# A change to a kernel

A Trainium2 kernel in raw Bass. Each change is traced through the code before it is run; then its result is given, and at the end why.

## The inputs

From the reference program:

~~~python
kernel_name = 'mk_cond_resid_d2_seqx_r2_08221c'
_drawn_inputs = setup_inputs
def setup_inputs(seed: int=0):
    np.random.seed(seed)
    _w = jnp.asarray
    def _rec_inputs():
        import jax
        import jax.numpy as jnp
        _rk = jax.random.key(seed)
        x = -0.0003929 + 0.9999 * jax.random.normal(jax.random.fold_in(_rk, 1), (4, 1024, 1024), jnp.float32)
        _lenS = 1024 - jax.random.randint(jax.random.fold_in(_rk, 7), (4,), 0, max(1, 1024 // 4) + 1, jnp.int32)
        _lenS2 = 1024 - jax.random.randint(jax.random.fold_in(_rk, 8), (4,), 0, max(1, 1024 // 4) + 1, jnp.int32)
        cond_2048 = 0.00782532 + 1.00527 * jax.random.normal(jax.random.fold_in(_rk, 11), (4, 1024), jnp.float32)
        return (x, cond_2048)
    x, cond_2048 = _rec_inputs()
    def _L0_cond_setup():
        import jax, jax.numpy as jnp
        import numpy as np
        HEADS = 16
        EPS = 1e-06
        def _rms_norm(x, g):
            xf = x.astype(jnp.float32)
            y = xf * jax.lax.rsqrt(jnp.mean(xf * xf, axis=-1, keepdims=True) + EPS)
            return y.astype(x.dtype) * g
        key = jax.random.key(seed)
        ks = jax.random.split(key, 6)
        b, n, dim, emb_dim = (4, 1024, 1024, 1024)
        d_head = dim // HEADS
        return {'x': jax.random.normal(ks[0], (b, n, dim), jnp.float32), 'emb': jax.random.normal(ks[1], (b, 1, emb_dim), jnp.float32), 'W_emb': jax.random.normal(ks[2], (emb_dim, 2 * dim), jnp.float32) * emb_dim ** (-0.5), 'b_emb': jnp.zeros((2 * dim,), jnp.float32), 'g_norm': jnp.ones((dim,), jnp.float32), 'W_qkv': jax.random.normal(ks[3], (dim, 3 * dim), jnp.float32) * dim ** (-0.5), 'g_q': jnp.ones((d_head,), jnp.float32), 'g_k': jnp.ones((d_head,), jnp.float32), 'W_out': jax.random.normal(ks[4], (dim, dim), jnp.float32) * dim ** (-0.5)}
    _L0_cond_all = _L0_cond_setup()
    _L0_cond_in = {k: v for k, v in _L0_cond_all.items() if k in ('W_emb', 'b_emb', 'g_norm', 'W_qkv', 'g_q', 'g_k', 'W_out')}
    del _L0_cond_all
    def _L1_cond_setup():
        import jax, jax.numpy as jnp
        import numpy as np
        key = jax.random.key(seed)
        k1, k2, k3 = jax.random.split(key, 3)
        B, L, D, K = (4, 2048, 1024, 4)
        x = jax.random.normal(k1, (B, L, D), dtype=jnp.float32)
        w = jax.random.normal(k2, (K, 1, D), dtype=jnp.float32) * 0.1
        b = jax.random.normal(k3, (D,), dtype=jnp.float32) * 0.1
        return {'x': x, 'w': w, 'b': b}
    _L1_cond_all = _L1_cond_setup()
    _L1_cond_in = {k: v for k, v in _L1_cond_all.items() if k in ('b',)}
    del _L1_cond_all
    return {'x': x, 'cond_2048': cond_2048, 'L0_cond_W_emb': _L0_cond_in['W_emb'], 'L0_cond_b_emb': _L0_cond_in['b_emb'], 'L0_cond_g_norm': _L0_cond_in['g_norm'], 'L0_cond_W_qkv': _L0_cond_in['W_qkv'], 'L0_cond_g_q': _L0_cond_in['g_q'], 'L0_cond_g_k': _L0_cond_in['g_k'], 'L0_cond_W_out': _L0_cond_in['W_out'], 'L1_cond_b': _L1_cond_in['b']}
def setup_inputs(seed=0):
    import zlib
    import numpy as np
    out = dict(_drawn_inputs(seed))
    spreads = {'L0_cond_b_emb': (0.0, 0.1),
     'L0_cond_g_norm': (1.0, 0.578),
     'L0_cond_g_q': (1.0, 0.6),
     'L0_cond_g_k': (1.0, 0.6)}
    factors = {}
    for name, (base, spread) in spreads.items():
        noise = np.random.default_rng([zlib.crc32(name.encode()), seed]).standard_normal(out[name].shape)
        drawn = base * np.exp(spread * noise) if base else spread * noise
        out[name] = jnp.asarray(drawn.astype(out[name].dtype))
    for name, factor in factors.items():
        out[name] = (out[name] * factor).astype(out[name].dtype)
    return out
~~~

## The kernel

This version passes the check below. Parts that the changes do not touch are left out, as marked.

~~~python
from contextlib import ExitStack
import numpy as np
import concourse.bass as bass
from concourse import mybir
P = 128
F32 = mybir.dt.float32
F16 = mybir.dt.float16
U32 = mybir.dt.uint32
I32 = mybir.dt.int32
ALU = mybir.AluOpType
ACT = mybir.ActivationFunctionType
AX = mybir.AxisListType
RMAX = bass.bass_isa.ReduceOp.max
EPS = 1e-6
DH = 64
# ... lines 16 to 18 left out
QKV_DOWN = 2.0 ** -16
# ... lines 20 to 23 left out
def need(eng, sem, count):
    if isinstance(count, int) and count <= 0:
        return
    eng.wait_ge(sem, count)
def dims(x, W_qkv):
    B, N, D = x.shape
    K = D // P
    assert N == D and K == 8 and B >= 3 and W_qkv.shape == (D, 3 * D)
    return B, N, D, K
def bass_cond_attention_conv(nc, x, cond, W_emb, b_emb, g_norm, W_qkv, g_q, g_k, W_out, b_conv, out):
    B, N, D, K = dims(x, W_qkv)
    U = B * K
    with ExitStack() as ctx:
        def sb(name, shape, dt):
            return ctx.enter_context(nc.sbuf_tensor(name, shape, dt))
        const = dict(
            eye32=sb("eye32", [P, P], F32), eye16=sb("eye16", [P, P], F16),
# ... lines 41 to 45 left out
            carry=sb("carry", [P, U], F32),
            g_qk=sb("g_qk", [P, DH], F32),
            l_scale=sb("l_scale", [P, 1], F32),
            taps=sb("taps", [P, B, K], F32), conv_b=sb("conv_b", [P, K], F32),
# ... lines 50 to 53 left out
        o_dram = nc.dram_tensor("o_dram", [B * (K // 2) * K, P, 4 * P], F16, kind="Internal").ap()
# ... lines 55 to 57 left out
def prepare(nc, const, w_dram, mod_dram, x, cond, W_emb, b_emb, g_norm, W_qkv, g_q, g_k, W_out, b_conv):
    B, N, D, K = dims(x, W_qkv)
    NE = 2 * D // 512
    rows = B * K + 4 * K
    row_embb, row_g, row_cb = B * K, B * K + 2 * K, B * K + 3 * K
    with ExitStack() as ctx:
# ... lines 64 to 67 left out
        def sem(name):
            return ctx.enter_context(nc.semaphore(name))
# ... lines 70 to 169 left out
            nc.gpsimd.tensor_copy(const["eye16"][:], const["eye32"][:]).then_inc(eyed, 1)
# ... lines 171 to 175 left out
        def _(act):
            act.wait_ge(wo_scaled, 1)
            for c in range(K):
                nc.scalar.activation(const["wo"][:, c, 0, :], wo_raw[:, c, :], ACT.Copy,
                                     scale=wo_top[:, 3:4]).then_inc(wo_hi, 1)
            for c in range(K):
# ... lines 182 to 184 left out
                for j in range(3):
                    nc.scalar.activation(by_head(c, 0, j), raw_by_head(c, j), ACT.Copy,
                                         scale=wq_inv[:, c:c + 1]).then_inc(wq_hi, 1)
# ... lines 188 to 193 left out
            nc.tensor.transpose(ps_s[:, 0:rows], small[:], const["eye32"][0:rows, 0:rows]).then_inc(small_t, 1)
# ... lines 195 to 211 left out
        def _(v):
# ... lines 213 to 221 left out
            nc.vector.tensor_copy(smallT[:], ps_s[:, 0:rows]).then_inc(small_c, 1)
# ... lines 223 to 308 left out
            step(nc.vector.tensor_copy(const["taps"][:], smallT[:, 0:B * K].rearrange("p (b c) -> p b c", c=K)))
            step(nc.vector.tensor_scalar(const["taps"][:, B - 1, :], const["taps"][:, B - 1, :], 1.0, None, ALU.add))
            step(nc.vector.tensor_copy(const["conv_b"][:], smallT[:, row_cb:rows]))
def main(nc, const, w_dram, mod_dram, xn_dram, o_dram, x, W_qkv, out):
    B, N, D, K = dims(x, W_qkv)
    U = B * K
    NS = 2 * K
    HN = N // 2
    KH = K // 2
    NG = K // 2
    QG = 2 * P
    TAPS = B
    H = TAPS - 1
    INV_UP = 2.0 ** 22
    x_t = x.rearrange("b n d -> (b n) d")
    out_t = out.rearrange("b n d -> (b n) d")
    with ExitStack() as ctx:
# ... lines 326 to 329 left out
        def sem(name):
            return ctx.enter_context(nc.semaphore(name))
        w_sb = sb("w_sb", [P, K, 2, 6 * DH], F16)
        xn_sb = sb("xn_sb", [P, K, 2 * K, P], F16)
        stage = sb("stage", [P, 2, 2 * KH, 3 * DH], F32)
        x_in = sb("x_in", [P, D], F32)
# ... lines 336 to 345 left out
        oT = sb("oT", [P, QG], F32)
        oT_pair = sb("oT_pair", [P, 2, QG], F16)
        oT_in = sb("oT_in", [P, K, 2, QG], F16)
        xr = sb("xr", [P, 2, HN], F32)
        eye_x = sb("eye_x", [P, P], F32)
        one = sb("one", [P, 1], F32)
        y_now = sb("y_now", [P, 2], F32)
        yT = sb("yT", [P, 4, H + QG], F32)
        ends = sb("ends", [P, K, H], F32)
        acc = sb("acc", [P, 4, QG], F32)
        pair = sb("pair", [P, 2, D], F16)
        pairT = sb("pairT", [P, 2 * K, P], F16)
        rows = sb("rows", [P, 2, D], F32)
# ... lines 359 to 364 left out
        scores = psum("scores", [P, 2, N], F32)
        values = psum("values", [P, 512], F32)
        proj = psum("proj", [P, 2, 512], F32)
        misc = psum("misc", [P, 512], F32)
        gate = sem("gate")
        w_in = [sem(f"w_in{i}") for i in range(4)]
        xn_in = [sem(f"xn_in{i}") for i in range(K)]
# ... lines 372 to 378 left out
        x_mod = sem("x_mod")
        x_hi = sem("x_hi")
        x_lo = sem("x_lo")
        xT_in = sem("xT_in")
        x_st = sem("x_st")
        qkv_mm = sem("qkv_mm")
        qkv_ev = sem("qkv_ev")
        h_sq = sem("h_sq")
        h_ss = sem("h_ss")
# ... lines 388 to 391 left out
        h_lo = sem("h_lo")
        v_hi = sem("v_hi")
        v_lo = sem("v_lo")
        h_tr = sem("h_tr")
        h_ev = sem("h_ev")
# ... lines 397 to 400 left out
        exp_done = sem("exp_done")
# ... lines 402 to 413 left out
        o_hi = sem("o_hi")
        o_low = sem("o_low")
        o_st = sem("o_st")
# ... lines 417 to 423 stand in the diff
        op_mm = sem("op_mm")
        y_ev = sem("y_ev")
        halo = sem("halo")
        cv = sem("cv")
# ... lines 428 to 433 stand in the diff
            ((1, 3, 4), (2, 0, 4), (3, 0, 1)),
            ((3, 1, 4), (4, 0, 4)),
            ((5, 0, 4), (6, 0, 2)),
# ... lines 437 to 439 left out
        def in_units(unit, eng, load_rows=None):
            for u in range(U):
                if load_rows and u % K == 0 and u // K + 1 < B:
                    load_rows(u // K + 1)
# ... lines 444 to 457 stand in the diff
            return isinstance(u, int)
        @block.sync
        def _(sp):
# ... lines 461 to 467 left out
            def load_x(v):
                need(sp, x_lo, v)
                passed()
                sp.wait_ge(h_ss, 2 * (v - K) + 2)
                passed()
                sp.dma_start(x_in[:], x_t[bass.ds(v * P, P), :]).then_inc(x_ld, 16)
            def transpose_x(v, pair_, xT_, done):
                sp.wait_ge(x_lo, v + 1)
                passed()
                sp.dma_start_transpose(xT_, pair_.rearrange("p a n -> p (a n)")).then_inc(done, 16)
            def store_xn(v):
# ... lines 479 to 482 left out
                sp.dma_start(xn_dram[bass.ds(v - K, 1)].rearrange("a p n -> (a p) n"),
                             pairT[:].rearrange("p c n -> p (c n)")).then_inc(x_st, 16)
            def keep_xn(v):
                sp.wait_ge(xn_in[K - 1], 16 * (v // K + 1))
                sp.wait_ge(xT_in, 16 * (v - K))
                sp.sem_inc(xT_in, 16)
                sp.wait_ge(x_st, 16 * (v - K))
                sp.sem_inc(x_st, 16)
# ... lines 491 to 497 left out
            def load_xn(b, t):
                sp.wait_ge(qkv_mm, K * (b * K - 1) + t + 1)
                sp.wait_ge(x_st, 16 * ((b - 1) * K + t + 1))
                sp.dma_start(xn_sb[:, t].rearrange("p c n -> p (c n)"), xn_dram[(b - 1) * K + t]
                             ).then_inc(xn_in[t], 16)
# ... lines 503 to 509 left out
            def store_o(u, g):
                sp.wait_ge(o_low, NG * u + g + 1)
                passed()
                sp.dma_start(o_dram[bass.ds((u // K) * (NG * K) + g * K + u % K, 1)].rearrange("a p n -> (a p) n"),
                             oT_pair[:].rearrange("p s n -> p (s n)")).then_inc(o_st, 16)
            def load_oT(T):
                need(sp, op_mm, 2 * T)
                passed()
                sp.wait_ge(o_st, 16 * (NG * (T + K - 1) + 2))
                passed()
                sp.dma_start(oT_in[:].rearrange("p c s n -> p c (s n)"),
                             o_dram[bass.ds(T * (K // 2), K)].rearrange("c p n -> p c n")).then_inc(oT_ld, 16)
            def x_block(T, par):
                return x_t[bass.ds((T - par) * P, QG), par * HN:(par + 1) * HN].rearrange("(a p) n -> p a n", p=P)
            def load_xr(T, par):
                need(sp, op_mm, 2 * T)
                passed()
                sp.dma_start(xr[:], x_block(T, par)).then_inc(xr_ld, 16)
            def store_out(T, par, hh):
                sp.wait_ge(f_ev, 2 * T + hh + 1)
# ... lines 530 to 548 stand in the diff
                batch_ends = static(u) and u // K + 1 < B
                direct = batch_ends and u % K == K - 1
# ... lines 551 to 565 stand in the diff
                    if p == 1:
                        if begun:
                            store_o(u - 1, 2)
                        if outs and not last:
                            load_xr(T, par)
                    if p == 2:
                        if xs and direct:
                            transpose_x(v, pair, xn_sb[:, K - 1], xn_in[K - 1])
                        elif xs:
                            if begun:
                                sp.wait_ge(x_st, 16 * u)
                                passed()
                            transpose_x(v, pair, pairT[:], xT_in)
                    if p == 3:
                        if fins:
                            store_out(T - 1, 1 - par, 0)
                        if begun:
                            store_o(u - 1, 3)
                        if xs and direct:
                            keep_xn(v)
                        elif xs:
# ... lines 587 to 598 stand in the diff
                    if p == 6:
                        if xs and not (static(u) and v + 1 >= U):
                            load_x(v + 1)
                        if more:
                            load_w(w + 1, 2)
# ... lines 604 to 610 stand in the diff
            for v in range(K):
                sp.dma_start(first_x[v], x_t[v * P:(v + 1) * P, :]).then_inc(first_x_ld[v], 16)
                if v == 0:
# ... lines 614 to 616 left out
            for v in range(K):
                transpose_x(v, first_pair[v % 4], xn_sb[:, v], xn_in[v])
            for i in range(4):
                load_w(1, i)
            load_x(K)
# ... lines 622 to 645 stand in the diff
                need(pe, exp_done, slot(u, 2 * p))
                if p == 0:
                    pe.wait_ge(h_ev, 3 * u + 2)
                    pe.wait_ge(k_ev, u + 1)
                if p == KH:
                    pe.wait_ge(h_ev, 3 * u + 3)
# ... lines 652 to 661 left out
            def attend(u, g, par, part):
                n = NG * u + g
                if part == 0:
                    pe.wait_ge(inv_ev, n + 1)
                    if g == 0:
                        pe.wait_ge(v_lo, 2 * u + 2)
                    for i in range(4):
                        pe.wait_ge(pT_in[4 * (g % 2) + i], 16 * (2 * u + g // 2 + 1))
                for c in range(part * KH, (part + 1) * KH):
                    for i, j in ((0, 0), (1, 0), (0, 1)):
                        for h in range(2):
                            first = 4 * (g % 2) + h
# ... lines 674 to 690 left out
            def project(w, t, q0, q1, fins=None):
                if q0 == 0:
# ... lines 693 to 695 left out
                    if fins is not None and t < 2:
                        pe.wait_ge(y_ev, 2 * fins + t + 1)
                    if static(w) and w % K == 0:
                        pe.wait_ge(xn_in[t], 16 * (w // K + 1))
# ... lines 700 to 705 left out
                if q1 == 4:
                    last.then_inc(qkv_mm, 1)
            def stacks(w, hf, j, bank, free):
                pe.wait_ge(h_hi, 2 * w + hf + 1)
                pe.wait_ge(h_lo, 2 * w + hf + 1)
                need(pe, *free)
                f16_bank = bank.bitcast(F16).rearrange("p (a n) -> p a n", a=2)
                for a in range(2):
                    for t in range(KH):
# ... lines 715 to 749 stand in the diff
                last = u + 1 == U
                for p in range(K):
# ... lines 752 to 754 left out
                    elif p % 2 == 0 and begun:
# ... lines 756 to 766 left out
                    if outs and p >= 5 and not last:
                        free0 = ((oT_ld, 8 * (T - par) + 16), (xr_ld, 16 * (T + 1)), (eye_done, T - par + 2),
                                 (qkv_ev, K * w + 7) if qkv else (y_ev, 2 * T - 1))
                        free1 = ((h_ev, 3 * w + 2) if qkv else (y_ev, 2 * T),)
                        if p == 5:
                            out_product(T, par, 0, 0, oT_in, xr, free0)
# ... lines 773 to 788 stand in the diff
                    if fins and p == 1:
                        out_transposes(T - 1, 0, (k_ev, u + 1))
                    if fins and p == 4:
                        out_transposes(T - 1, 1, (f_ev, 2 * T - 1))
# ... lines 793 to 801 left out
            stacks(0, 0, 0, misc[:], (qkv_ev, 0))
            stacks(0, 0, 1, proj[:, 1, :], (qkv_ev, K))
            stacks(0, 1, 1, misc[:], (h_ev, 1))
# ... lines 805 to 825 stand in the diff
                s = 2 * p + h
                act.wait_ge(bias_done, slot(u, s) + 1)
                need(act, lo_done, slot(u, s) - 1)
                if s % 4 == 0:
                    need(act, inv_done, NG * u + s // 4 - 7)
                nc.scalar.activation(prob[:, h, :], scores[:, h, :], ACT.Exp, bias=bias[:, s:s + 1],
                                     scale=const["l_scale"][:, 0:1],
                                     accum_out=total[:, par * NS + s:par * NS + s + 1]).then_inc(exp_done, 1)
            def high(u, p, h):
                s = 2 * p + h
                act.wait_ge(exp_done, slot(u, s) + 1)
                need(act, pT_in[(s + 4) % 8], 16 * (2 * u + (s + 4) // 8))
                nc.scalar.activation(p_pair[:, s % 4, 0, :], prob[:, h, :], ACT.Copy).then_inc(hi_done, 1)
            def read_projection(w, t):
                hf = t // KH
                act.wait_ge(qkv_mm, K * w + t + 1)
# ... lines 842 to 844 left out
                nc.scalar.activation(stage[:, hf, 2 * (t % KH):2 * (t % KH) + 2, :],
                                     proj[:, t % 2, 0:6 * DH].rearrange("p (h n) -> p h n", h=2), ACT.Copy,
                                     scale=QKV_DOWN).then_inc(qkv_ev, 1)
            def squares(w, hf, free):
# ... lines 849 to 851 left out
                nc.scalar.activation(square[:].rearrange("p (t n) -> p t n", n=2 * DH),
                                     stage[:, hf, :, 0:2 * DH], ACT.Square).then_inc(h_sq, 1)
# ... lines 854 to 861 left out
            def high_values(w, par, hf):
                act.wait_ge(qkv_ev, K * w + (hf + 1) * KH)
                need(act, pv_done, NG * (w - 1))
                nc.scalar.activation(v_pair[:, par, 2 * KH * hf:2 * KH * (hf + 1), 0:DH],
                                     stage[:, hf, :, 2 * DH:3 * DH], ACT.Copy).then_inc(v_hi, 1)
            def read_stacks(w, par, hf, j, count, bank, done=h_ev):
                act.wait_ge(h_tr, 4 * w + count + 1)
                nc.scalar.activation(stack[:, par, 2 * j:2 * j + 2, hf * HN:(hf + 1) * HN],
                                     bank.bitcast(F16).rearrange("p (a n) -> p a n", a=2),
                                     ACT.Copy).then_inc(done, 1)
            def x_square(v, i, ring, buffer, loaded, dump, free):
                act.wait_ge(*loaded)
# ... lines 874 to 877 left out
            def x_high(v, buffer, pair_, free):
                act.wait_ge(x_mod, v + 1)
                need(act, *free)
                nc.scalar.activation(pair_[:, 0], buffer, ACT.Copy).then_inc(x_hi, 1)
            def inverse_rows(u, g):
                n = NG * u + g
                act.wait_ge(inv_tr, n + 1)
                need(act, all_mm, n)
                nc.scalar.activation(inv_row[:], inv_bank, ACT.Copy).then_inc(inv_ev, 1)
            def read_inverses(u, g):
                n = NG * u + g
                act.wait_ge(all_mm, n + 1)
                need(act, o_done, n)
                nc.scalar.activation(inv_all[:], values[:, QG:2 * QG], ACT.Copy,
                                     scale=1.0 / INV_UP).then_inc(all_ev, 1)
# ... lines 893 to 900 stand in the diff
                nc.scalar.activation(eye_x[:], const["eye32"][:], ACT.Copy,
                                     scale=y_now[:, 1:2]).then_inc(eye_done, 2)
# ... lines 903 to 915 stand in the diff
                last = u + 1 == U
                for p in range(K):
                    if last and p == 2:
# ... lines 919 to 927 stand in the diff
                        inverse_rows(u - 1, 3)
                    if p == 0:
                        if fins:
                            read_y(T - 1, T + par, 1)
# ... lines 932 to 1010 left out
            squares(0, 1, (h_ss, 1))
            read_stacks(0, 0, 0, 0, 0, misc[:])
            read_stacks(0, 0, 0, 1, 1, proj[:, 1, :])
            high_halves(0, 1)
            read_stacks(0, 0, 1, 1, 2, misc[:], k_ev)
# ... lines 1016 to 1037 stand in the diff
        def _(pool):
            def half_power(w, hf):
                pool.wait_ge(h_ms, 2 * w + hf + 1)
                need(pool, h_n, 2 * (2 * w + hf))
                nc.gpsimd.tensor_tensor(rs[:], ms[:], const["power"][:, 0:4 * KH], ALU.pow).then_inc(h_pw, 1)
            def half_low(w, hf):
# ... lines 1044 to 1049 left out
                last.then_inc(h_lo, 1)
            def low_values(w, par, hf):
                pool.wait_ge(v_hi, 2 * w + hf + 1)
                vp = v_pair[:, par, 2 * KH * hf:2 * KH * (hf + 1), :]
                nc.gpsimd.tensor_tensor(vp[:, :, DH:2 * DH], stage[:, hf, :, 2 * DH:3 * DH], vp[:, :, 0:DH],
                                        ALU.subtract).then_inc(v_lo, 1)
# ... lines 1056 to 1059 left out
                                        ALU.pow).then_inc(x_pw, 1)
            def x_low(v, buffer, pair_):
                pool.wait_ge(x_hi, v + 1)
# ... lines 1063 to 1069 stand in the diff
                for p in range(K):
                    if p == 0 and xs:
                        x_power(v, par, 2)
# ... lines 1073 to 1104 left out
        def _(dve):
# ... lines 1106 to 1114 left out
            def low(u, p, h):
                s = 2 * p + h
                dve.wait_ge(hi_done, slot(u, s) + 1)
                nc.vector.tensor_tensor(p_pair[:, s % 4, 1, :], prob[:, h, :], p_pair[:, s % 4, 0, :],
                                        ALU.subtract).then_inc(lo_done, 1)
            def read_keys(w, par):
                dve.wait_ge(h_tr, 4 * w + 3)
                nc.vector.tensor_copy(stack[:, par, 2:4, HN:2 * HN],
                                      misc[:].bitcast(F16).rearrange("p (a n) -> p a n", a=2)).then_inc(k_ev, 1)
            def sums(w, hf):
                n = 2 * w + hf
                dve.wait_ge(h_sq, n + 1)
                nc.vector.tensor_reduce(ms[:], square[:].rearrange("p (t d) -> p t d", d=DH), axis=AX.X,
                                        op=ALU.add).then_inc(h_ss, 1)
                dve.wait_ge(h_ss, n + 1)
# ... lines 1130 to 1151 left out
            def x_shift(v, buffer):
                dve.wait_ge(x_mul, v + 1)
                nc.vector.tensor_tensor(buffer, buffer, rows[:, 1], ALU.add).then_inc(x_mod, 1)
            def invert(u, g, par):
                n = NG * u + g
                dve.wait_ge(exp_done, slot(u, 4 * g) + 4)
# ... lines 1158 to 1164 left out
                nc.vector.scalar_tensor_tensor(out=inv_pair[:, g % 2, :, 2:4], in0=one_, scalar=INV_UP,
                                               in1=inv_pair[:, g % 2, :, 0:2], op0=ALU.mult,
                                               op1=ALU.subtract).then_inc(inv_done, 1)
            def scale_values(u, g):
# ... lines 1169 to 1172 left out
                nc.vector.tensor_tensor(oT[:], values[:, 0:QG], inv_all[:], ALU.mult).then_inc(o_done, 1)
            def set_scale(T):
                need(dve, y_ev, 2 * T)
                need(dve, eye_done, T)
                for i, name in enumerate(("y_scale", "back")):
                    nc.vector.tensor_scalar(y_now[:, i:i + 1], one[:], const[name][:, bass.ds(T, 1)], None,
                                            ALU.mult).then_inc(y_set, 1)
            def convolve(T, par, hh, i):
# ... lines 1181 to 1202 stand in the diff
                begun = not (static(u) and u == 0)
                last = u + 1 == U
                for p in range(K):
# ... lines 1206 to 1224 left out
                    if p == 3 and fins:
                        convolve(T - 1, 1 - par, 1, 1)
                    if p == 4 and qkv:
                        normalise(w, 0)
                    if p == 5 and qkv:
# ... lines 1230 to 1237 stand in the diff
                        convolve(T, par, 0, 0)
                    elif p == 7 and qkv:
                        read_keys(w, 1 - par)
# ... lines 1241 to 1260 left out
            for hf in range(2):
                sums(0, hf)
                normalise(0, hf)
# ... lines 1264 to 1274 stand in the diff
def kernel(**inputs):
    import numpy as _np
    import concourse.bacc as _bacc
# ... lines 1278 to 1289 left out
~~~

## The check

Each version is built for the chip and then run in the instruction-level simulator with its race detector on. The run must end, and the outputs must be finite and agree with the reference within bounds. A version can fail by a data race, a semaphore race, a deadlock, NaN or inf, wrong values, a read of memory that it has not written, or a refusal by the build. The simulator fills memory that was never written with NaN and refuses most reads of bytes that still belong to an earlier tile.

## Change 1, to the kernel above

~~~diff
--- before.py
+++ after.py
@@ -417,7 +417,9 @@
         oT_ld = sem("oT_ld")
         last_oT_ld = [sem(f"last_oT_ld{i}") for i in range(NG)]
         xr_ld = sem("xr_ld")
-        last_xr_ld = [sem(f"last_xr_ld{i}") for i in range(3)]
+        last_xr_ld = [sem(f"last_xr_ld{i}") for i in range(K + 1)]
+        op_first = sem("op_first")
+        y_first = sem("y_first")
         one_done = sem("one_done")
         y_set = sem("y_set")
         eye_done = sem("eye_done")
@@ -428,6 +430,7 @@
         f_tr = sem("f_tr")
         f_ev = sem("f_ev")
         f_st = [sem(f"f_st{i}") for i in range(2)]
+        odd_st = [sem(f"odd_st{i}") for i in range(2)]
         block = ctx.enter_context(nc.Block())
         quarters = (
             ((0, 0, 4), (1, 0, 3)),
@@ -444,14 +447,35 @@
                 unit(u, u % 2, qkv=u + 1 < U, xs=u + K < U, outs=u >= K, fins=u > K)
         last_oT = [xn_sb[:, 2 * i:2 * i + 2].rearrange("p a c n -> p (a c n)").rearrange(
             "p (c s n) -> p c s n", c=K, s=2) for i in range(NG)]
-        last_xr = [w_sb[:].rearrange("p c s n -> p (c s n)").bitcast(F32)[:, i * D:(i + 1) * D].rearrange(
-            "p (a n) -> p a n", a=2) for i in range(3)]
+        w_f32 = w_sb[:].rearrange("p c s n -> p (c s n)").bitcast(F32)
+        last_xr = [x_.rearrange("p (a n) -> p a n", a=2) for x_ in (
+            pairT[:].rearrange("p c n -> p (c n)").bitcast(F32),
+            rows[:, 0], rows[:, 1], pair[:].rearrange("p a n -> p (a n)").bitcast(F32), x_in[:],
+            w_f32[:, 0:D], w_f32[:, D:2 * D], w_f32[:, 2 * D:3 * D],
+            xr[:].rearrange("p a n -> p (a n)"))]
+        stage_f32 = stage[:].rearrange("p a t n -> p (a t n)")
+        last_yT = stage_f32[:, 0:4 * (H + QG)].rearrange("p (m n) -> p m n", m=4)
+        last_acc = stage_f32[:, 4 * (H + QG):4 * (H + 2 * QG)].rearrange("p (m n) -> p m n", m=4)
         first_x = [pT[:, i].rearrange("p c n -> p (c n)").bitcast(F32) for i in range(K)]
         first_pair = [p_pair[:, i] for i in range(4)]
         square = x_in
         inv_bank = values[0:4, QG:QG + P].bitcast(F16)
-        def fin(hh):
-            return acc[:, 2 * hh:2 * hh + 2, :].rearrange("p m n -> p (m n)")
+        def odd_tail(T):
+            return static(T) and T >= U - K - 1 and T % 2 == 1
+        def yT_of(T):
+            return last_yT if odd_tail(T) else yT[:]
+        def acc_of(T):
+            return last_acc if odd_tail(T) else acc[:]
+        def fin(T, hh):
+            return acc_of(T)[:, 2 * hh:2 * hh + 2, :].rearrange("p m n -> p (m n)")
+        def stored(T, hh):
+            if odd_tail(T):
+                return odd_st[hh], 8 * (T - (U - K - 1)) + 16
+            if static(T) and T >= U - K:
+                return f_st[hh], 16 * (U - K - 1) + 8 * (T - (U - K)) + 16
+            return f_st[hh], 16 * (T + 1)
+        def o_half(u, g, i):
+            return last_oT[g][:, K - 1, i] if u == U - 1 else oT_pair[:, i]
         def slot(u, s):
             return NS * u + s
         def static(u):
@@ -530,19 +554,29 @@
                 passed()
                 cols = (4 * par + 2 * hh) * P
                 sp.dma_start(out_t[bass.ds((T - par) * P, QG), cols:cols + QG].rearrange("(a p) n -> p a n", p=P),
-                             fin(hh).rearrange("p (a n) -> p a n", a=2)).then_inc(f_st[hh], 16)
+                             fin(T, hh).rearrange("p (a n) -> p a n", a=2)).then_inc(stored(T, hh)[0], 16)
             def load_last_oT(g):
-                sp.wait_ge(o_st, 16 * (NG * (U - 1) + g + 1))
+                sp.wait_ge(o_st, 16 * (NG * (U - 2) + g + 1))
                 sp.wait_ge(qkv_mm, K * U)
-                sp.dma_start(last_oT[g].rearrange("p c s n -> p c (s n)"),
-                             o_dram[((B - 1) * NG + g) * K:((B - 1) * NG + g + 1) * K].rearrange("c p n -> p c n")
-                             ).then_inc(last_oT_ld[g], 16)
+                first = ((B - 1) * NG + g) * K
+                sp.dma_start(last_oT[g][:, 0:K - 1].rearrange("p c s n -> p c (s n)"),
+                             o_dram[first:first + K - 1].rearrange("c p n -> p c n")).then_inc(last_oT_ld[g], 16)
             def load_last_xr(i):
-                T = U - K + i
-                sp.wait_ge(qkv_mm, K * U)
-                if i >= 3:
-                    sp.wait_ge(op_mm, 2 * (T - 2))
-                sp.dma_start(last_xr[i % 3], x_block(T, i % 2)).then_inc(last_xr_ld[i % 3], 16)
+                T = U - K - 1 + i
+                if i == 0:
+                    sp.wait_ge(x_st, 16 * (U - K))
+                elif i < 3:
+                    sp.wait_ge(x_mod, U)
+                elif i == 3:
+                    sp.wait_ge(xn_in[K - 1], 16 * B)
+                elif i == 4:
+                    sp.wait_ge(h_ss, 2 * U)
+                    sp.wait_ge(x_lo, U)
+                elif i < 8:
+                    sp.wait_ge(qkv_mm, K * U)
+                else:
+                    sp.wait_ge(op_mm, 2 * (U - K - 1))
+                sp.dma_start(last_xr[i], x_block(T, T % 2)).then_inc(last_xr_ld[i], 16)
             def unit(u, par, qkv, xs, outs, fins):
                 w, v, T = u + 1, u + K, u - K
                 more = qkv and not (static(u) and u + 2 >= U)
@@ -551,15 +585,15 @@
                 begun = not (static(u) and u == 0)
                 last = u + 1 == U
                 for p in range(K):
-                    if last and p == 0:
-                        load_xr(T, par)
                     for h in range(2):
                         if p:
                             transpose_p(u, 2 * p - 2 + h)
                         elif begun:
                             transpose_p(u - 1, NS - 2 + h)
-                    if last and p == 0:
-                        for i in range(3):
+                    if u + 2 == U and p == 7:
+                        load_last_xr(0)
+                    if last:
+                        for i in ((1,), (), (2,), (), (3,), (4,), (5,), (6,))[p]:
                             load_last_xr(i)
                     if p == 0 and outs and par == 0:
                         load_oT(T)
@@ -587,12 +621,11 @@
                             store_xn(v)
                     if p == 6 and fins:
                         store_out(T - 1, 1 - par, 1)
-                    if last and p == 6:
-                        load_last_oT(0)
-                    if last and p == 7:
-                        store_out(T, par, 0)
+                    if last and p in (1, 3, 5):
+                        load_last_oT(p // 2)
+                    if p == 5 and not last:
+                        store_o(u, 0)
                     if p == 5:
-                        store_o(u, 0)
                         if more:
                             load_w(w + 1, 0)
                             load_w(w + 1, 1)
@@ -604,7 +637,8 @@
                     if p == 7:
                         if more:
                             load_w(w + 1, 3)
-                        store_o(u, 1)
+                        if not last:
+                            store_o(u, 1)
                     if batch_ends and u % K == K - 2:
                         for t in ((), (), (0, 1), (2, 3), (4,), (5, 6), (), ())[p]:
                             load_xn(u // K + 1, t)
@@ -622,24 +656,15 @@
             in_units(unit, sp, load_rows)
             for h in range(2):
                 transpose_p(U - 1, NS - 2 + h)
-            load_last_oT(1)
-            load_last_xr(3)
-            store_out(U - K - 1, 1, 1)
-            store_o(U - 1, 2)
-            load_last_oT(2)
-            store_out(U - K, 0, 0)
-            load_last_xr(4)
-            store_out(U - K, 0, 1)
-            store_o(U - 1, 3)
             load_last_oT(3)
-            for i in range(1, K):
-                T = U - K + i
-                if 5 <= i + 4 < K:
-                    load_last_xr(i + 4)
+            for i in range(7, K + 1):
+                load_last_xr(i)
+            for T in range(U - K - 1, U):
                 for hh in range(2):
-                    store_out(T, i % 2, hh)
+                    store_out(T, T % 2, hh)
             for hh in range(2):
-                sp.wait_ge(f_st[hh], 16 * U)
+                sp.wait_ge(*stored(U - 1, hh))
+                sp.wait_ge(*stored(U - 2, hh))
         @block.tensor
         def _(pe):
             def score(u, p, par):
@@ -715,35 +740,47 @@
                         last = nc.tensor.transpose(f16_bank[:, a, t * P:(t + 1) * P], qk_pair[:, j, a, t, :],
                                                    const["eye16"][:])
                 last.then_inc(h_tr, 1)
-            def out_product(T, par, hh, i, oT_, xr_, free):
+            def out_product(T, par, hh, i, oT_, xr_, free, c0=0, c1=K):
                 m = 4 * par + 2 * hh + i
-                if i == 0:
-                    for wait in free:
-                        need(pe, *wait)
+                for wait in free:
+                    need(pe, *wait)
                 dst = proj[:, hh, i * QG:(i + 1) * QG]
-                for c in range(K):
+                for c in range(c0, c1):
                     for a, b in ((0, 0), (0, 1), (1, 0)):
                         nc.tensor.matmul(dst, const["wo"][:, c, b, m * P:(m + 1) * P], oT_[:, c, a, :],
-                                         start=(c == 0 and a == b == 0), stop=False)
+                                         start=(c == 0 and a == b == 0 and c1 == K), stop=False)
+                if c1 < K:
+                    return
                 for a in range(2):
                     last = nc.tensor.matmul(dst[:, a * P:(a + 1) * P], xr_[:, a, (2 * hh + i) * P:(2 * hh + i + 1) * P],
-                                            eye_x[:], start=False, stop=(a == 1))
+                                            eye_x[:], start=False, stop=(a == 1 and (c0 == 0 or i == 1)))
                 if i == 1:
                     last.then_inc(op_mm, 1)
+                elif T == U - 1 and hh == 1:
+                    last.then_inc(op_first, 1)
             def out_transposes(T, hh, free):
                 pe.wait_ge(cv, 16 * T + 8 * (hh + 1))
                 need(pe, *free)
                 for a in range(2):
                     for i in range(2):
                         last = nc.tensor.transpose(misc[:, (2 * a + i) * P:(2 * a + i + 1) * P],
-                                                   acc[:, 2 * hh + i, a * P:(a + 1) * P], const["eye32"][:])
+                                                   acc_of(T)[:, 2 * hh + i, a * P:(a + 1) * P], const["eye32"][:])
                 last.then_inc(f_tr, 1)
-            def tail_product(i, hh):
-                T = U - K + i
-                loaded = ((last_oT_ld[i // 2], 16), (last_xr_ld[i % 3], 16 * (i // 3 + 1)), (eye_done, U - K + 2))
+            def tail_transposes(T, hh):
+                out_transposes(T, hh, (f_ev, 2 * T + hh))
+            def tail_begin(hh, i):
+                T, par = U - K, 0
+                if i == 0:
+                    need(pe, y_ev, 2 * T + hh - 1)
+                    nc.tensor.matmul(proj[:, hh, :], const["eye16"][0:4, 0:P],
+                                     const["eye16"][0:4, 8:9].to_broadcast([4, 2 * QG]), start=True, stop=False)
+                out_product(T, par, hh, i, last_oT[0], None, ((last_oT_ld[0], 16),), 0, K - 1)
+            def tail_product(i, hh, c0=0):
+                T, g = U - K + i, i // 2
+                free = ((last_oT_ld[g], 16), (o_low, NG * (U - 1) + g + 1), (last_xr_ld[i + 1], 16),
+                        (eye_done, U - K + 2), (y_ev, 2 * T + hh - 1))
                 for m in range(2):
-                    out_product(T, i % 2, hh, m, last_oT[i // 2], last_xr[i % 3],
-                                loaded + ((y_ev, 2 * T + hh - 1),))
+                    out_product(T, i % 2, hh, m, last_oT[g], last_xr[i + 1], free if m == 0 else (), c0)
             def unit(u, par, qkv, xs, outs, fins):
                 w, T = u + 1, u - K
                 begun = not (static(u) and u == 0)
@@ -773,16 +810,13 @@
                             out_product(T, par, 0, 1, oT_in, xr, ())
                         else:
                             out_product(T, par, 1, p - 6, oT_in, xr, free1)
-                    if last and p in (1, 3):
-                        loaded = ((oT_ld, 8 * (T - par) + 16), (xr_ld, 16 * (T + 1)), (eye_done, T - par + 2))
+                    if last and p < 4:
                         hh = p // 2
-                        free = (h_ev, 3 * U) if hh == 0 else (y_ev, 2 * T)
-                        for i in range(2):
-                            out_product(T, par, hh, i, oT_in, xr, loaded + (free,))
-                    if last and p == 6:
-                        out_transposes(T, 0, (f_ev, 2 * T))
-                    if last and p >= 6:
-                        tail_product(0, p - 6)
+                        out_product(T, par, hh, p % 2, oT_in, last_xr[0],
+                                    ((oT_ld, 8 * (T - par) + 16), (last_xr_ld[0], 16), (eye_done, T - par + 2),
+                                     (y_ev, 2 * T) if hh else (h_ev, 3 * U)))
+                    elif last:
+                        tail_begin((p - 4) // 2, p % 2)
                     if qkv and outs and p == 5:
                         stacks(w, 0, 0, misc[:], (f_ev, 2 * T if fins else 0))
                         stacks(w, 0, 1, proj[:, 1, :], (qkv_ev, K * w + 8))
@@ -805,21 +839,25 @@
             stacks(0, 1, 0, proj[:, 0, :], (qkv_ev, K - 1))
             in_units(unit, pe)
             attend(U - 1, 2, 1, 1)
-            out_transposes(U - K - 1, 1, (f_ev, 2 * (U - K) - 1))
+            for hh in range(2):
+                tail_product(0, hh, K - 1)
             tail_product(1, 0)
             inverses(U - 1, 3)
+            tail_transposes(U - K - 1, 0)
             tail_product(1, 1)
-            out_transposes(U - K, 0, (f_ev, 2 * (U - K)))
+            tail_transposes(U - K - 1, 1)
             attend(U - 1, 3, 1, 0)
+            tail_transposes(U - K, 0)
             attend(U - 1, 3, 1, 1)
-            out_transposes(U - K, 1, (f_ev, 2 * (U - K) + 1))
             for i in range(2, K):
                 T = U - K + i
-                for hh in range(2):
-                    tail_product(i, hh)
-                    out_transposes(T - 1, hh, (f_ev, 2 * T - 2 + hh))
+                tail_product(i, 0)
+                tail_transposes(T - 2, 1)
+                tail_product(i, 1)
+                tail_transposes(T - 1, 0)
+            tail_transposes(U - 2, 1)
             for hh in range(2):
-                out_transposes(U - 1, hh, (f_ev, 2 * U - 2 + hh))
+                tail_transposes(U - 1, hh)
         @block.scalar
         def _(act):
             def exponent(u, p, h, par):
@@ -893,8 +931,11 @@
             def o_high(u, g):
                 n = NG * u + g
                 act.wait_ge(o_done, n + 1)
-                need(act, o_st, 16 * n)
-                nc.scalar.activation(oT_pair[:, 0], oT[:], ACT.Copy).then_inc(o_hi, 1)
+                if u == U - 1:
+                    act.wait_ge(qkv_mm, K * U)
+                else:
+                    need(act, o_st, 16 * n)
+                nc.scalar.activation(o_half(u, g, 0), oT[:], ACT.Copy).then_inc(o_hi, 1)
             def scaled_eye(T):
                 act.wait_ge(y_set, T + 2)
                 need(act, op_mm, 2 * T)
@@ -903,13 +944,23 @@
             def read_y(T, scales, hh):
                 act.wait_ge(y_set, scales)
                 act.wait_ge(op_mm, 2 * T + hh + 1)
-                need(act, cv, 16 * (T - 1) + 8 * (hh + 1))
-                nc.scalar.activation(yT[:, 2 * hh:2 * hh + 2, H:H + QG],
+                if T == U - K - 1:
+                    act.wait_ge(h_lo, 2 * U)
+                    act.wait_ge(v_lo, 2 * U)
+                else:
+                    need(act, cv, 16 * (T - (2 if static(T) and T >= U - K else 1)) + 8 * (hh + 1))
+                nc.scalar.activation(yT_of(T)[:, 2 * hh:2 * hh + 2, H:H + QG],
                                      proj[:, hh, :].rearrange("p (m n) -> p m n", m=2), ACT.Copy,
                                      scale=y_now[:, 0:1]).then_inc(y_ev, 1)
+            def read_last_y(i):
+                T = U - 1
+                act.wait_ge(*((op_first, 1), (op_mm, 2 * U))[i])
+                act.wait_ge(cv, 16 * (T - 1))
+                nc.scalar.activation(yT_of(T)[:, 2 + i, H:H + QG], proj[:, 1, i * QG:(i + 1) * QG], ACT.Copy,
+                                     scale=y_now[:, 0:1]).then_inc((y_first, y_ev)[i], 1)
             def read_out(T, hh):
                 act.wait_ge(f_tr, 2 * T + hh + 1)
-                nc.scalar.activation(fin(hh), misc[:], ACT.Copy).then_inc(f_ev, 1)
+                nc.scalar.activation(fin(T, hh), misc[:], ACT.Copy).then_inc(f_ev, 1)
             def unit(u, par, qkv, xs, outs, fins):
                 w, v, T = u + 1, u + K, u - K
                 begun = not (static(u) and u == 0)
@@ -919,9 +970,6 @@
                         read_y(T, T - par + 2, 0)
                     if last and p == 4:
                         read_y(T, T - par + 2, 1)
-                    if last and p == 7:
-                        read_out(T, 0)
-                        read_y(U - K, U - K + 2, 0)
                     if p % 2 == 1 and p >= 3:
                         inverse_rows(u, (p - 3) // 2)
                     elif p == 1 and begun:
@@ -1016,22 +1064,29 @@
             read_stacks(0, 0, 1, 0, 3, proj[:, 0, :])
             high_values(0, 0, 1)
             in_units(unit, act)
+            scales = U - K + 2
             read_inverses(U - 1, 2)
-            read_y(U - K, U - K + 2, 1)
+            read_y(U - K, scales, 0)
+            read_y(U - K, scales, 1)
             o_high(U - 1, 2)
+            read_y(U - K + 1, scales, 0)
+            inverse_rows(U - 1, 3)
+            read_out(U - K - 1, 0)
+            read_y(U - K + 1, scales, 1)
             read_out(U - K - 1, 1)
-            read_y(U - K + 1, U - K + 2, 0)
-            inverse_rows(U - 1, 3)
-            read_y(U - K + 1, U - K + 2, 1)
             read_out(U - K, 0)
             read_inverses(U - 1, 3)
-            read_out(U - K, 1)
             o_high(U - 1, 3)
-            for i in range(2, K):
-                T = U - K + i
-                for hh in range(2):
-                    read_y(T, U - K + 2, hh)
-                    read_out(T - 1, hh)
+            for T in range(U - K + 2, U):
+                read_y(T, scales, 0)
+                read_out(T - 2, 1)
+                if T + 1 < U:
+                    read_y(T, scales, 1)
+                else:
+                    read_last_y(0)
+                    read_last_y(1)
+                read_out(T - 1, 0)
+            read_out(U - 2, 1)
             for hh in range(2):
                 read_out(U - 1, hh)
         @block.gpsimd
@@ -1063,7 +1118,7 @@
                 nc.gpsimd.tensor_tensor(pair_[:, 1], buffer, pair_[:, 0], ALU.subtract).then_inc(x_lo, 1)
             def o_lower(u, g):
                 pool.wait_ge(o_hi, NG * u + g + 1)
-                nc.gpsimd.tensor_tensor(oT_pair[:, 1], oT[:], oT_pair[:, 0], ALU.subtract).then_inc(o_low, 1)
+                nc.gpsimd.tensor_tensor(o_half(u, g, 1), oT[:], o_half(u, g, 0), ALU.subtract).then_inc(o_low, 1)
             def unit(u, par, qkv, xs, outs, fins):
                 w, v = u + 1, u + K
                 begun = not (static(u) and u == 0)
@@ -1181,22 +1236,27 @@
                 n = 4 * T + 2 * hh + i
                 m = 2 * hh + i
                 c = 4 * par + m
-                dve.wait_ge(y_ev, 2 * T + hh + 1)
-                need(dve, f_st[hh], 16 * T)
+                y_, acc_ = yT_of(T), acc_of(T)
+                if T == U - 1 and m == 2:
+                    dve.wait_ge(y_first, 1)
+                else:
+                    dve.wait_ge(y_ev, 2 * T + hh + 1)
+                if T != U - K - 1:
+                    need(dve, *stored(T - (2 if static(T) and T >= U - K else 1), hh))
                 need(dve, halo, 2 * n)
-                nc.vector.tensor_scalar(yT[:, m, 0:H], ends[:, c, :], const["carry"][:, bass.ds(T, 1)], None,
+                nc.vector.tensor_scalar(y_[:, m, 0:H], ends[:, c, :], const["carry"][:, bass.ds(T, 1)], None,
                                         ALU.mult).then_inc(halo, 1)
                 for k in range(TAPS - 1, -1, -1):
                     if k == TAPS - 1:
-                        nc.vector.tensor_scalar(acc[:, m, :], yT[:, m, k:k + QG], const["taps"][:, k, c:c + 1],
+                        nc.vector.tensor_scalar(acc_[:, m, :], y_[:, m, k:k + QG], const["taps"][:, k, c:c + 1],
                                                 const["conv_b"][:, c:c + 1], ALU.mult, ALU.add).then_inc(cv, 1)
                         dve.wait_ge(halo, 2 * n + 1)
-                        nc.vector.tensor_copy(ends[:, c, :], yT[:, m, QG:QG + H]).then_inc(halo, 1)
+                        nc.vector.tensor_copy(ends[:, c, :], y_[:, m, QG:QG + H]).then_inc(halo, 1)
                         dve.wait_ge(halo, 2 * n + 2)
                     else:
                         dve.wait_ge(cv, 4 * n + TAPS - 1 - k)
-                        nc.vector.scalar_tensor_tensor(out=acc[:, m, :], in0=yT[:, m, k:k + QG],
-                                                       scalar=const["taps"][:, k, c:c + 1], in1=acc[:, m, :],
+                        nc.vector.scalar_tensor_tensor(out=acc_[:, m, :], in0=y_[:, m, k:k + QG],
+                                                       scalar=const["taps"][:, k, c:c + 1], in1=acc_[:, m, :],
                                                        op0=ALU.mult, op1=ALU.add).then_inc(cv, 1)
             def unit(u, par, qkv, xs, outs, fins):
                 w, v, T = u + 1, u + K, u - K
@@ -1230,8 +1290,6 @@
                         sums(w, 1)
                     if p == 6 and qkv and not outs:
                         normalise(w, 1)
-                    if last and p >= 4:
-                        convolve(T, par, p // 2 - 2, p % 2)
                     if last and p == 5:
                         set_scale(U - K)
                     if p == 7 and outs and not last:
@@ -1264,11 +1322,11 @@
             in_units(unit, dve)
             invert(U - 1, 3, 1)
             scale_values(U - 1, 2)
-            for T in range(U - K, U):
+            for T in range(U - K - 1, U):
                 for hh in range(2):
                     for i in range(2):
                         convolve(T, T % 2, hh, i)
-                if T == U - K + 1:
+                if T == U - K:
                     scale_values(U - 1, 3)
 _INS = ["x", "cond_2048", "L0_cond_W_emb", "L0_cond_b_emb", "L0_cond_g_norm", "L0_cond_W_qkv",
         "L0_cond_g_q", "L0_cond_g_k", "L0_cond_W_out", "L1_cond_b"]
~~~

### Trace

1. Hunks, with B=4, K=8, U=32, NG=4, QG=256, H=3.
- New semaphores: `last_xr_ld[0..8]`, `op_first`, `y_first`, `odd_st[0..1]`.
- `last_xr` becomes nine views (`pairT`, `rows`, `pair`, `x_in`, `w_sb`, `xr`); `last_yT` and `last_acc` alias `stage` for odd T≥23; new `stored`, `o_half`.
- SP: `store_out` increments `stored(...)`; `load_last_oT` loads 7 chunks; `load_last_xr` gets new waits; `store_o` is dropped for u=31; new tail order.
- PE: `out_product` splits by `c0,c1`; `tail_begin` adds a zeroing matmul into `proj[:, hh]`; new tail order.
- ACT: `o_high` writes `last_oT[g][:, 7]`; new `read_y` waits; `read_last_y`; new tail order.
- Pool: `o_lower` uses `o_half`.
- DVE: `convolve` on the new buffers; T=23 moves to the tail.

2. Aliases. `stage` holds 2·8·192 = 3072 fp32; `last_yT` takes 0..1036, `last_acc` 1036..2060. It fits. The first write is `read_y(23,…,0)`, behind `h_lo>=64` and `v_lo>=64`; DVE writes follow `y_ev>=47`. Each `last_xr` view is 1024 fp32, and `w_f32` holds exactly 3072.

3. `stored`. In-unit stores T=0..22 bring `f_st` to 368. T=24 gives 384, T=26 400, T=30 432. `odd_st`: T=23 gives 16, T=25 32, T=31 80. `convolve(24)` waits `stored(22)`=368, `convolve(25)` waits `odd_st` 16. Each store is issued only after the previous one on its semaphore completed (via `convolve`, `f_tr`, `f_ev`), so the counts are unambiguous.

4. `last_xr` loads. i=0 into `pairT`: `x_st>=384` is `keep_xn(31)`'s increment, made after waiting 368. i=1,2 into `rows`: `x_mod>=32`, the last `x_shift`. i=3 into `pair`: `xn_in[7]>=64`, the direct transpose. i=4 into `x_in`: `h_ss>=64`, `x_lo>=32`. i=5..7 into `w_sb`: `qkv_mm>=256`. i=8 into `xr`: `op_mm>=46`, end of T=22. Load i carries T=23+i, and `tail_product(i)` (T=24+i) reads `last_xr[i+1]`: indices agree.

5. `load_last_oT(g)` waits `o_st>=16*(121+g)`, meaning `store_o(30,g)`. `store_o(30,2)` is issued at u=31 p=1, before `load_last_oT(2)` at p=5; `store_o(30,3)` at p=3, before the tail's `load_last_oT(3)`. `o_st` ends at 16·124 = 1984, which g=3 needs. Chunk 7 is written by `o_high` and `o_lower`, disjoint from DMA chunks 0..6, and read behind `o_low>=125+g`.

6. `tail_begin`. At p=4 PE waits `y_ev>=47` (`read_y(23,0)`, ACT p=2); at p=6 `y_ev>=48` (ACT p=4, needing `op_mm>=48` from PE p=3). The stationary `eye16[0:4,0:128]` against column 8 of partitions 0..3, which is zero, writes zeros to 128×512, one bank, with `start=True`. The Trainium skill, "PSUM — Partial Sum Buffer", states that the first flag clears the bank's written bits and the write sets those of its columns, so both halves then accumulate with `start=False`. `tail_product(0,hh,7)` has `c==0` false and adds chunk 7. `stop` comes only at i=1, a single close per bank. The moving operand has step 0 via `to_broadcast`; on its legality the Trainium skill does not say.

7. Normal products with c0=0: i=1 restarts the bank after i=0 has finished, which keeps i=0's data. Sound for T≥25.

8. Does the tail order deadlock? PE tail: `attend(31,2,1)`, `tail_product(0,0)`, `(0,1)` (op_mm 49, 50), `tail_product(1,0)` needs `y_ev>=49`; ACT runs `read_inverses(31,2)`, then `read_y(24,0)` needing `cv>=16·22+8`, met in unit 31. `read_y(24,1)`, then `o_high(31,2)` after DVE `scale_values(31,2)`. `read_y(25,0)` waits `cv>=16·23+8`: DVE `convolve(23,…)` needs only `y_ev>=47`. `inverse_rows(31,3)` follows PE `inverses(31,3)`. `read_out(23,0)` gives `f_ev` 47, `read_out(23,1)` 48, `read_out(24,0)` 49; PE `tail_transposes` wait 46, 47, 48. DVE `scale_values(31,3)` after T=24 needs `attend(31,3)` and `read_inverses(31,3)`, neither of which needs `convolve(25)`. Loop at T=26: PE `tail_product(2,0)` waits `y_ev>=51`; ACT `read_y(26,0)`, `read_out(24,1)`; the orders match to T=31. SP `load_last_xr(7)`, `(8)` precede the stores. No cycle.

9. Does `read_y` overwrite `yT` early? `read_y(26,hh)` waits `cv>=16·24+8(hh+1)`, the end of `convolve(24,hh)`, same buffer. `acc` rewrite waits `stored(T-2)`, which follows the transposes and `read_out`. Closed.

10. `misc` in `tail_transposes(23,0)`: waits `f_ev>=46`, the last `read_out(22,1)`. Nothing else printed uses `misc` in unit 31.

11. `read_last_y(0)`. It waits `op_first>=1`, which the last matmul of `out_product(31,1,1,0,…)` increments, and then reads `proj[:, 1, 0:256]`. `proj` is [P,2,512] fp32, so `proj[:,1]` is one 2 KiB bank. PE goes straight on to m=1 with `free=()`: 26 matmuls into `proj[:, 1, 256:512]`, all 128 partitions, same bank. What orders ACT's read against those writes? ACT waits only `op_first` and `cv>=480`; PE waits for nothing before m=1, and `y_first` is awaited only by DVE. `cv>=480` is the end of `convolve(29)`, unrelated to PE's m=1. The Trainium skill, "PSUM — Partial Sum Buffer", states that a TensorE write and a ScalarE read of one bank and quadrant collide even at disjoint columns, and that guards go by bank. The m=1 first matmul also has `start=True`, touching the whole bank's bits. The two accesses are unordered on every schedule, and overlap is the purpose of the split: a PSUM bank conflict.

12. Remainder. `read_last_y(1)` waits `op_mm>=64` and brings `y_ev` to 64. `convolve(31,1,1,0)` waits `y_first`; `convolve(31,1,1,1)` waits `y_ev>=64`. `o_high(31,g)` drops the `o_st` wait but writes `last_oT`, behind `qkv_mm>=256`. The final waits, `odd_st` 80 and `f_st` 432, are reachable.

13. Weighing. The step-0 moving operand is the one place the build could refuse, but no printed rule forbids it. Counts, aliases and order close through T=30. The printed lines show one unordered pair: ACT's `read_last_y(0)` against PE's writes into `proj` bank 1 for T=31. The forecast is a data race by PSUM bank conflict; a pass is possible only if the detector goes by bytes rather than banks.

Verdict before the run: it fails with a data race (chance of passing: 30 in 100).

### Result

The version failed with a data race.

~~~text
PsumBankConflict: PSUM bank conflict (core 0): Activation READ(proj) and the earlier PE WRITE(proj) both use PSUM bank 6, partitions 0-31, and nothing orders them: the earlier instruction is PE instruction #20383 and engine Activation is only synchronized with PE instructions through #20362.
Prior Instruction I-27531 :  PE Matmult out=[dt.float32@proj_set+768:[[1024, 128], [1, 256]]] in=[dt.float16@xn_sb_set+15616:[[16384, 128], [1, 256]], dt.float16@wo_set+13184:[[16384, 128], [1, 128]]] start_tensor_calc=False stop_tensor_calc=False tile_size=(128, 128) tile_position=(0, 0) 
Current Instruction I-34120 : ACT Activation wait:S[cv]>=480 out=[dt.float32@stage_set+521:[[3072, 128], [1, 256]]] in=[dt.float32@proj_set+512:[[1024, 128], [1, 256]], 0, dt.float32@y_now_set:[[2, 128], [1, 1]], 0] func=ActivationFunctionType.Copy  update:S[y_first]++1
~~~

## Trying a fix

Step 11 found this pair: the PE write at `proj_set+768` is the m=1 product, the Activation read at `proj_set+512` is `read_last_y(0)`, both in bank 6. PE #20383 is 21 past the covered #20362. Making m=1 wait for `y_first` orders them and keeps the split.

~~~diff
--- before.py
+++ after.py
@@ -781,5 +781,6 @@
                         (eye_done, U - K + 2), (y_ev, 2 * T + hh - 1))
                 for m in range(2):
-                    out_product(T, i % 2, hh, m, last_oT[g], last_xr[i + 1], free if m == 0 else (), c0)
+                    held = ((y_first, 1),) if T == U - 1 and hh == 1 else ()
+                    out_product(T, i % 2, hh, m, last_oT[g], last_xr[i + 1], free if m == 0 else held, c0)
             def unit(u, par, qkv, xs, outs, fins):
                 w, T = u + 1, u - K
~~~

The first m=1 matmul for T=31 now follows the read's `y_first` increment, and `read_last_y(1)` still follows `op_mm`. A deadlock is the new risk: the read needs `op_first`, `cv>=480` and the earlier ACT work, all fed by PE instructions issued before the wait, so no cycle forms. Other tail products refill a bank behind `y_ev`. What remains is a fault hidden later in the tail, which the printed counts do not show. Chance of passing: 90 in 100.

The patched version passed the check.

The passing run bears out that the wait on `y_first` removes the conflict and that the tail neither deadlocks nor gives wrong values; the patched version was not run on a chip. The patch cures the fault. It gives up the overlap of the i=1 matmuls of T=31, hh=1 with the read of the first half, but keeps the early read and the early start of its convolution.

## Why change 1 failed

The deciding rule is the one that step 11 cites: a TensorE write and a ScalarE read of one bank and quadrant collide even at disjoint columns. A chip would be harmed when the two overlap: a collision error and possibly wrong data read (not run). Before the change, `read_y` waited for `op_mm`, incremented after i=1, so both halves had finished.

The trace in hindsight. Step 11 decided it, and it holds: both halves in one bank, `free=()` before m=1, and no wait between them. Steps 2, 4, 8 and 10 rested partly on left-out lines: `half_low`, `load_rows`, `inverses`, `scale_values` and parts of the unit bodies. The last sentence of step 10 is too broad: the printed `out_transposes(T - 1, 0, (k_ev, u + 1))` at p=1 and `out_transposes(T - 1, 1, (f_ev, 2 * T - 1))` at p=4 also use `misc` in unit 31, both before the `read_out(22,1)` that the step waits for. The results settle two doubts. The build accepted the `to_broadcast` moving operand of step 6; on the chip that is not run. For a TensorE write and a ScalarE read in PSUM the detector goes by bank and quadrant, not by bytes, which closes the reservation in step 13. The trace named no second fault, and the run of the patched version showed none.

To carry over. When a change lets ScalarE or VectorE read a matmul result earlier, work out the 2 KiB bank of the read and list the TensorE writes issued after the incrementing matmul; a write to the same bank and quadrant, even to other columns, needs an order, another bank or another quadrant.
